# A change to a kernel

A Trainium2 kernel in raw Bass. Each change is traced through the code before it is run; then its result is given, and at the end why.

## The inputs

From the reference program:

~~~python
kernel_name = 'mk_audio_tower_d1_tok_audfeat512_r4_7a560d'
~~~

The reference program's inputs, by name, type and shape:

~~~text
x: float32 [8, 750, 128]
L0_tok_W: float32 [128, 640]
L0_tok_b: float32 [128]
L0_tok_gamma: float32 [128]
L0_tok_beta: float32 [128]
L0_attn_Wq: float32 [128, 128]
L0_attn_bq: float32 [128]
L0_attn_Wk: float32 [128, 128]
L0_attn_bk: float32 [128]
L0_ffn_pos_w: float32 [128, 1, 3]
L0_ffn_pos_b: float32 [128]
L0_ffn_qkv_w: float32 [384, 128]
L0_ffn_qkv_b: float32 [384]
L0_ffn_wo_w: float32 [128, 128]
L0_ffn_wo_b: float32 [128]
~~~

## The kernel

This version passes the check below. Parts that the changes do not touch are left out, as marked.

~~~python
from contextlib import ExitStack
import concourse.bass as bass
from concourse import mybir
P = 128
F32 = mybir.dt.float32
BF16 = mybir.dt.bfloat16
ALU = mybir.AluOpType
ACT = mybir.ActivationFunctionType
AX = mybir.AxisListType
STEPS = 48
FIRST, LAST_PERIOD = 8, 56
START = 0
S0_AT = ((10, "G"), (14, "F"), (18, "F"), (22, "F"), (26, "F"), (29, "F"))
S1_AT = ((11, "F"), (14, "G"), (18, "G"), (22, "G"), (26, "G"), (29, "G"))
MAX_AT = ((12, "b"), (16, "a"), (20, "a"), (24, "a"), (28, "a"), (31, "a"))
EXP_AT = (12, 16, 20, 24, 28, 31)
P_AT = (13, 17, 21, 25, 30, 32)
A_AT = (16, 20, 24, 28, 31, 34)
Y_AT = A_AT[-1] + 2
FRONT = {(1, "F"): "h_rows0", (1, "G"): "h_rows1", (7, "F"): "xn_cols0", (8, "G"): "xn_cols1",
         (8, "F"): "q0", (9, "F"): "k0", (9, "G"): "q1", (10, "F"): "k1",
         (Y_AT + 2, "F"): "y_cols0", (Y_AT + 2, "G"): "y_cols1", (Y_AT + 5, "F"): "qh0", (Y_AT + 5, "G"): "qh1",
         (Y_AT + 6, "F"): "kh0", (Y_AT + 6, "G"): "kh1", (Y_AT + 8, "F"): "v0", (Y_AT + 9, "F"): "v1"}
for _t in range(6):
    for _at, _name in ((S0_AT[_t], "S0"), (S1_AT[_t], "S1"), ((P_AT[_t], "F"), "P0"), ((P_AT[_t], "G"), "P1"),
                       ((A_AT[_t], "F"), "A0")):
        assert _at not in FRONT
        FRONT[_at] = f"{_name}.{_t}"
END = {(48, "F"): "o_rows0", (48, "G"): "o_rows1", (50, "F"): "o_rows2", (51, "F"): "o_rows3",
       (53, "F"): "o_cols0", (53, "G"): "o_cols1", (54, "F"): "out0", (54, "G"): "out1"}
GROUP = 3
LANE = 32
VALUES_AT = 3
NEEDS = {"q0": "xn_cols0", "k0": "xn_cols0", "q1": "xn_cols1", "k1": "xn_cols1", "S0.0": "k0", "S1.0": "k1",
         "out0": "o_cols0", "out1": "o_cols1"} | {f"A0.{_t}": f"P1.{_t}" for _t in range(6)}
SLOT = {name: slot for (_, slot), name in (FRONT | END).items()}
def in_turn(jobs):
    return {name: n for n, (_, name) in enumerate(sorted(jobs.items()))}
TURN = END | {(j if j >= FIRST else j + STEPS, slot): name for (j, slot), name in FRONT.items()}
EARLY = {name for (j, _), name in FRONT.items() if j < FIRST}
assert len(TURN) == len(FRONT) + len(END) and all(j < STEPS - 1 for j, _ in FRONT)
FRONT_NO, TURN_NO, END_NO = in_turn(FRONT), in_turn(TURN), in_turn(END)
def jobs_since(name, slot=None, first_front=False):
    if first_front:
        return FRONT_NO[name] - FRONT_NO[NEEDS[name]]
    turn = list(TURN_NO)
    found = []
    for jobs in ([turn + turn] + ([turn + list(END_NO)] if name in END_NO else [])):
        at = len(jobs) - 1 - jobs[::-1].index(name)
        found += [at - n for n in range(at) if (SLOT[jobs[n]] == slot if slot else jobs[n] == NEEDS[name])]
    return min(found)
def audio_tower_kernel(nc: bass.Bass, x, tok_W, tok_b, tok_gamma, tok_beta, attn_Wq, attn_bq, attn_Wk, attn_bk,
                       pos_w, pos_b, qkv_w, qkv_b, wo_w, wo_b, out):
    B, T, C = x.shape
    TAPS = tok_W.shape[1] // C
    N = T - TAPS + 1
    H2 = N // 2
    NT = -(-N // P)
    NP = NT * P
    LAST = N - (NT - 1) * P
    XR = T // NT
    HEADS = 8
    D = C // HEADS
    DA = D + 1
    SCALE = float(C) ** -0.5
    EPS = 1e-5
    WEIGHT_LOADS = 14
    TPB = HEADS * NT
    GPH = NT // GROUP
    VW = HEADS * DA + LANE - DA
    BIG = float(2.0 ** 80)
    assert TPB == STEPS and N == 2 * H2 and XR * NT == T and C == P and H2 <= 512 and NT == 6 and B % 2 == 0
    PAIRS = ((0, 0), (0, 1), (0, 2), (1, 0), (1, 1), (2, 0))
    RQ = len(PAIRS) * D
    NF, NE = len(FRONT), len(END)
    qk_parts = nc.dram_tensor("qk_parts", [B, 2, 3, C, NP], BF16, kind="Internal").ap()
    def front_no(fb, name):
        if first(fb):
            return FRONT_NO[name]
        return (NF + NE) * fb + len(EARLY) + TURN_NO[name] - (NF + NE if name in EARLY else 0)
    def end_no(b, name):
        place = END_NO[name] if isinstance(b, int) and b == B - 1 else TURN_NO[name]
        return (NF + NE) * b + NF + len(EARLY) + NE + place
    def first(fb):
        return isinstance(fb, int) and fb == 0
    with ExitStack() as ctx:
        def sb(name, shape, dt=F32):
            return ctx.enter_context(nc.sbuf_tensor(name, shape, dt))
        def sem(name):
            return ctx.enter_context(nc.semaphore(name))
        pair = [ctx.enter_context(nc.psum_tensor(f"pair{i}", [P, 2, 512], F32)) for i in range(4)]
        ident = sb("ident", [P, P])
        ident_bf = sb("ident_bf", [P, P], BF16)
# ... lines 94 to 148 left out
        parts = sb("parts", [P, 2, 3, NP], BF16)
        v_rows = sb("v_rows", [P, NT, P])
        v_aug = sb("v_aug", [P, NT, VW])
        stack = sb("stack", [P, 2, 2, NP], BF16)
        top_a = sb("top_a", [P, 2, 8])
        top_b = sb("top_b", [P, 2, 8])
        rest = sb("rest", [P, 2, H2])
        shift = sb("shift", [P, 2, RQ + 2], BF16)
        pen = sb("pen", [P, 2, NP], BF16)
        wT = sb("wT", [P, 2, NT, GROUP, P])
        o_heads = sb("o_heads", [GROUP * LANE, GPH, HEADS, P])
        o_raw = sb("o_raw", [P, NT, HEADS * DA])
        o_inv = sb("o_inv", [P, NT, HEADS])
# ... lines 162 to 205 left out
        s_k01_stored = sem("k_parts_0_and_1_in_dram")
        s_k2_stored = sem("k_part_2_in_dram")
        s_seen = sem("parts_seen")
        s_v = sem("values_ready")
        s_stack = [sem(f"stack{u}_loaded") for u in range(2)]
        s_sc = sem("scores_ready")
        s_ta = sem("top_a_found")
        s_rest = sem("rest_ready")
        s_tb = sem("top_b_found")
        s_shift = sem("shift_ready")
        s_ones = sem("constant_rows_set")
        s_shift1 = sem("shift_part1")
        s_row = sem("shift_row")
        s_rowc = sem("shift_row_in_stack")
        s_pen = sem("penalty_ready")
        s_st = sem("masked_scoresT")
        s_wT = sem("weightsT_ready")
        s_pv = sem("head_output")
        s_o = sem("head_output_in_sbuf")
        s_oinv = sem("o_inverse")
        s_on = sem("o_normalised")
        s_res = sem("result_ready")
        s_out = sem("result_stored")
        def halves(ap):
            return ap.rearrange("p (h n) -> p h n", h=2)
        def stored(w, part):
            return (s_q_stored, 48) if w == 0 else (s_k01_stored, 32) if part < 2 else (s_k2_stored, 16)
        def parts_free(eng, w, part, fb):
            if not first(fb):
                sem, each = stored(w, part)
                eng.wait_ge(sem, each * fb)
        def copied(eng, number):
            eng.wait_ge(s_drain, number + 1)
        def periods(eng_period, eng):
            for j in range(START, TPB):
                eng_period(-1, j, front=0)
            for j in range(FIRST):
                eng_period(0, j, front=1)
            with eng.Fori(0, B - 1) as b:
                for j in range(FIRST, LAST_PERIOD):
                    eng_period(b, j, front=b + 1 + j // TPB)
            for j in range(FIRST, LAST_PERIOD):
                eng_period(B - 1, j, front=None)
        def begun(b):
            return not (isinstance(b, int) and b < 0)
        def steps(b, j, lag):
            i = j - lag
            if isinstance(b, int) and (b < 0 or (b == 0 and i < 0) or (b == B - 1 and i >= TPB)):
                return None, None
            return i, b * TPB + i
        def job_at(b, j, slot, front):
            if front is not None and (j % TPB, slot) in FRONT:
                name = FRONT[j % TPB, slot]
                return name, front, front_no(front, name)
            if begun(b) and (j, slot) in END:
                return END[j, slot], b, end_no(b, END[j, slot])
            if isinstance(b, int) and b == 0 and (j + TPB, slot) in END:
                return "none", None, end_no(-1, END[j + TPB, slot])
            return None, None, None
        def front_before(b, j, front):
            return B if isinstance(b, int) and b == B - 1 and j == FIRST else front
        def job_bank(b, name):
            if not begun(b):
                return pair[FRONT_NO[name] // 2 % 2][:, FRONT_NO[name] % 2, :], 4
            return pair[3][:, "FG".index(SLOT[name]), :], jobs_since(name, slot=SLOT[name])
        def groups(b, j, lag):
            i, n = steps(b, j, lag)
            if i is None or i % GROUP != GROUP - 1:
                return None, None
            return i, b * (TPB // GROUP) + i // GROUP
        def apart(ins):
            return ins.wait_op(s_id0, 2, "sem-ge")
        block = ctx.enter_context(nc.Block())
# ... lines 279 to 302 left out
            def store_parts(fb):
                for part, ready, each in ((0, s_p1, 2), (1, s_p2, 1), (2, s_p3, 1)):
                    for w in range(2):
                        sp.wait_ge(ready, each * (2 * fb + w + 1))
                        sp.dma_start(qk_parts[fb, w, part], parts[:, w, part, :]).then_inc(stored(w, part)[0], 16)
# ... lines 308 to 312 left out
                def wait_stored(w, part):
                    if h % HEADS == 0:
                        sem, each = stored(w, part)
                        sp.wait_ge(sem, each * (fb + 1))
                        sp.sem_inc(s_seen, 1)
# ... lines 318 to 328 left out
            def batch(b):
                for h in range(2, HEADS):
                    load_stack(b, h)
                if not isinstance(b, int):
                    store_parts(b + 1)
                    load_stack(b, HEADS)
                    load_stack(b, HEADS + 1)
                sp.wait_ge(s_res, 2 * b + 2)
                sp.dma_start(out[b, 0:(NT - 1) * P, :].rearrange("(t p) c -> p t c", p=P), res[:, 0:NT - 1, :]
                             ).then_inc(s_out, 16)
                sp.dma_start(out[b, (NT - 1) * P:N, :], res[0:LAST, NT - 1, :]).then_inc(s_out, 16)
# ... lines 340 to 351 left out
        def _(pool):
# ... lines 353 to 386 left out
            def front_ops(j, fb):
                for ln, at in ((0, 5), (1, Y_AT)):
                    if j == at:
                        pool.wait_ge(s_lmv, NT * (2 * fb + ln + 1))
                        apart(nc.gpsimd.tensor_scalar(ln_ve[:], ln_mv[:, :, 1], EPS, None, ALU.add)).then_inc(s_lve, 1)
                        pool.wait_ge(s_lve, 2 * fb + ln + 1)
                        nc.gpsimd.tensor_tensor(ln_pow[:], ln_ve[:], neg_half[:], ALU.pow).then_inc(s_lpow, 1)
                        pool.wait_ge(s_lpow, 2 * fb + ln + 1)
                        nc.gpsimd.tensor_tensor(ln_rstd[:], ln_pow[:], real[:], ALU.mult).then_inc(s_lrs, 1)
                if j - 1 in A_AT:
                    t = A_AT.index(j - 1)
                    copied(pool, front_no(fb, f"A0.{t}"))
                    nc.gpsimd.tensor_tensor(h2[:, t, :], att[:], h1[:, t, :], ALU.add).then_inc(s_h2, 1)
                if j == Y_AT + 3:
                    pool.wait_ge(s_h2, NT * fb + NT)
                    for t in range(NT):
                        nc.gpsimd.tensor_tensor(hT[:, fb, P * t:P * (t + 1)], h2[:, t, :], wob_row[:], ALU.add
                                                ).then_inc(s_resid, 1)
                for w, name, at in ((1, "kh1", Y_AT + 7), (0, "qh1", Y_AT + 6)):
                    if j == at:
                        copied(pool, front_no(fb, name))
                        nc.gpsimd.tensor_tensor(rem[:, w, :], qf[:, w, :], parts[:, w, 0, 0:N], ALU.subtract
                                                ).then_inc(s_rem, 1)
                    if j == at + 2:
                        pool.wait_ge(s_rem, 2 * fb + w + 1)
                        pool.wait_ge(s_p2, 2 * fb + w + 1)
                        parts_free(pool, w, 2, fb)
                        nc.gpsimd.tensor_tensor(parts[:, w, 2, 0:N], rem[:, w, :], parts[:, w, 1, 0:N], ALU.subtract
                                                ).then_inc(s_p3, 1)
            def values(fb):
                copied(pool, front_no(fb, "v1"))
                nc.gpsimd.tensor_tensor(v_aug[:, :, 0:HEADS * DA].rearrange("p t (h d) -> p t h d", d=DA)[:, :, :, 0:D],
                                        v_rows[:].rearrange("p t (h d) -> p t h d", d=D),
                                        vb_row[:].rearrange("p (h d) -> p h d", d=D).unsqueeze(1).broadcast_to(
                                            [P, NT, HEADS, D]), ALU.add).then_inc(s_v, 1)
            def period(b, j, front):
                i, n = steps(b, j, 1)
                if i is not None:
                    s = i % 2
                    pool.wait_ge(s_ta, n + 1)
                    if not (isinstance(b, int) and b == 0 and i < 2):
                        pool.wait_ge(s_row, n - 1)
                    apart(nc.gpsimd.tensor_copy(shift[:, s, RQ:RQ + 1], top_a[:, s, 0:1])).then_inc(s_shift1, 1)
                    pool.wait_ge(s_shift1, n + 1)
                    nc.gpsimd.tensor_tensor(shift[:, s, RQ + 1:RQ + 2], top_a[:, s, 0:1], shift[:, s, RQ:RQ + 1],
                                            ALU.subtract).then_inc(s_shift, 1)
                if front is not None:
                    front_ops(j % TPB, front)
                if j == TPB + VALUES_AT and not (isinstance(b, int) and b == B - 1):
                    pool.wait_ge(s_pv, (TPB // GROUP) * (b + 1))
                    values(b + 1)
                if isinstance(b, int) and b == 0 and j == VALUES_AT:
                    values(0)
                if begun(b) and j == 52:
                    pool.wait_ge(s_oinv, b + 1)
                    nc.gpsimd.tensor_tensor(o_n[:].rearrange("p t h d -> p (t h) d"),
                                            o_raw[:].rearrange("p t (h d) -> p (t h) d", d=DA)[:, :, 0:D],
                                            o_inv[:].rearrange("p t h -> p (t h)").unsqueeze(2).broadcast_to(
                                                [P, NT * HEADS, D]), ALU.mult).then_inc(s_on, 1)
                if begun(b) and j in (55,):
                    copied(pool, end_no(b, "out1"))
                    pool.wait_ge(s_out, 32 * b + 16)
                    for f in range(2):
                        nc.gpsimd.tensor_tensor(res[:, 3 * f:3 * f + 3, :].rearrange("p t c -> p (t c)"),
                                                proj[:, 3 * f:3 * f + 3, :].rearrange("p t c -> p (t c)"),
                                                hT[:, b, 3 * P * f:3 * P * (f + 1)], ALU.add).then_inc(s_res, 1)
            periods(period, pool)
        @block.tensor
        def _(pe):
            def mm(o, l, r, start=True, stop=True):
                return nc.tensor.matmul(o, lhsT=l, rhs=r, start=start, stop=stop, skip_group_check=True)
            pe.wait_ge(s_w_tok, 32)
            pe.wait_ge(s_id, 3)
            for c in range(TAPS):
                last = nc.tensor.transpose(pair[0][:, c // 3, P * (c % 3):P * (c % 3 + 1)], W_rows[:, c, :], ident[:])
            last.then_inc(s_wt, 1)
            pe.wait_ge(s_wc, 2)
            def tok(p, first):
                for u in range(2):
# ... lines 466 to 468 left out
                    for t in range(NT):
                        last = nc.tensor.transpose(pair[u][:, t // 3, XR * (t % 3):XR * (t % 3 + 1)],
                                                   x_sb[0:XR, u, t, :], ident[0:XR, 0:XR])
                    last.then_inc(s_xps, 1)
                for u in range(2):
                    pe.wait_ge(s_xT, 2 * p + u + 1)
                    if not first:
                        pe.wait_ge(s_h, 2 * p + u - 1)
                    for f in range(2):
                        for c in range(TAPS):
                            last = mm(pair[2 + u][:, f, 0:H2], W_cols[:, c, :], xT[:, u, H2 * f + c:H2 * f + c + H2],
                                      c == 0, c == TAPS - 1)
                    last.then_inc(s_conv, 1)
            tok(0, True)
            with pe.Fori(1, B // 2) as p:
# ... lines 484 to 487 left out
            for j in range(3):
                nc.tensor.transpose(pair[1][:, 0, P * j:P * (j + 1)], qkv_rows[:, j, :], ident[:])
            nc.tensor.transpose(pair[1][:, 1, 0:P], wo_rows[:], ident[:]).then_inc(s_wt, 1)
            pe.wait_ge(s_wc, 4)
            def turn(bank, blocks, src):
                for n, t in enumerate(blocks):
                    last = nc.tensor.transpose(bank[:, P * n:P * (n + 1)], src(t), ident[:])
                return last
            HALF = (range(0, 3), range(3, NT))
            def job(b, j, slot, front):
                name, fb, number = job_at(b, j, slot, front)
                if name is None:
                    return
                if name == "none":
                    pe.wait_ge(s_full, number)
                    pe.sem_inc(s_full, 1)
                    return
                kind = name.split(".")[0][:-1]
                bank, back = job_bank(b, name)
                i, _ = steps(b, j, 4)
                if slot == "G" and i is not None and not (isinstance(b, int) and b == 0 and i < GROUP - 1):
                    pe.wait_ge(s_o, b * (TPB // GROUP) + (i + 1) // GROUP)
                if name in NEEDS:
                    back = min(back, jobs_since(name, first_front=not begun(b)))
                if not isinstance(number, int) or number >= back:
                    pe.wait_ge(s_drain, number - back + 1)
                half = int(name.split(".")[0][-1])
                t = int(name.split(".")[1]) if "." in name else None
                tokens = slice(H2 * half, H2 * (half + 1))
                if kind == "h_rows":
                    pe.wait_ge(s_hb, fb + 1)
                    last = turn(bank, HALF[half], lambda t: hb[:, P * t:P * (t + 1)])
                elif kind == "xn_cols":
                    pe.wait_ge(s_xn, NT * fb + 3 * half + 3)
                    last = turn(bank, HALF[half], lambda t: xn[:, t, :])
                elif kind == "q":
                    last = mm(bank[:, 0:H2], Wq_sb[:], xnT[:, tokens])
                elif kind == "k":
                    last = mm(bank[:, 0:H2], Wk_sb[:], xnT[:, tokens])
                elif kind == "S":
                    last = mm(bank[:, 0:H2], qT[:, P * t:P * (t + 1)], kT[:, tokens])
                elif kind == "P":
                    pe.wait_ge(s_prob, NT * fb + t + 1)
                    last = turn(bank, HALF[half], lambda j: prob[:, P * j:P * (j + 1)])
                elif kind == "A":
                    for k in range(NT):
                        last = mm(bank[:, 0:P], probT[:, k, :], xn[:, k, :], k == 0, k == NT - 1)
                elif kind == "y_cols":
                    pe.wait_ge(s_yn, NT * fb + 3 * half + 3)
                    last = turn(bank, HALF[half], lambda t: yn[:, t, :])
                elif kind in ("qh", "kh"):
                    pe.wait_ge(s_y2, fb + 1)
                    last = mm(bank[:, 0:H2], qkv_cols[:, ("qh", "kh").index(kind), :], y2T[:, tokens])
                elif kind == "v":
                    for n, k in enumerate(HALF[half]):
                        last = mm(bank[:, P * n:P * (n + 1)], y2T[:, P * k:P * (k + 1)], qkv_cols[:, 2, :])
                elif kind == "o_rows":
                    h0, g = 4 * (half // GPH), half % GPH
                    pe.wait_ge(s_o, (TPB // GROUP) * fb + GPH * (h0 + 3) + g + 1)
                    for m in range(4):
                        last = nc.tensor.transpose(bank[:, GROUP * LANE * m:GROUP * LANE * (m + 1)],
                                                   o_heads[:, g, h0 + m, :], ident[0:GROUP * LANE, 0:GROUP * LANE])
                elif kind == "o_cols":
                    pe.wait_ge(s_on, fb + 1)
                    last = turn(bank, HALF[half], lambda t: o_n[:, t, :, :].rearrange("p h d -> p (h d)"))
                elif kind == "out":
                    for n, k in enumerate(HALF[half]):
                        last = mm(bank[:, P * n:P * (n + 1)], oT[:, P * k:P * (k + 1)], wo_cols[:])
                last.then_inc(s_full, 1)
            def period(b, j, front):
                i, n = steps(b, j, 0)
                if i is not None:
                    s, u = i % 2, (i // NT) % 2
                    if i % NT == 0:
                        pe.wait_ge(s_stack[u], 96 * (b * (HEADS // 2) + i // (2 * NT) + 1))
                    if isinstance(b, int) and b == 0 and i == 0:
                        pe.wait_ge(s_ones, 2)
                        pe.wait_ge(s_drain, NF)
                    if not (isinstance(b, int) and b == 0 and i < 2):
                        pe.wait_ge(s_pen, n - 1)
                    for f in range(2):
                        last = mm(pair[s][:, f, 0:H2], stack[0:RQ, u, 0, P * (i % NT):P * (i % NT + 1)],
                                  stack[0:RQ, u, 1, H2 * f:H2 * (f + 1)])
                    last.then_inc(s_sc, 1)
                i, n = steps(b, j, 2)
                if i is not None:
                    s, u = i % 2, (i // NT) % 2
                    pe.wait_ge(s_rowc, n + 1)
                    pe.wait_ge(s_pen, n + 1)
                    if not (isinstance(b, int) and b == 0 and i < 1):
                        pe.wait_ge(s_wT, n)
                    for f in range(2):
                        o = pair[2][:, f, :]
                        for k in range(3):
                            keys = slice(P * (3 * f + k), P * (3 * f + k + 1))
                            dst = o[:, P * k:P * (k + 1)]
                            mm(dst, stack[0:RQ + 2, u, 1, keys], stack[0:RQ + 2, u, 0, P * (i % NT):P * (i % NT + 1)],
                               True, False)
                            last = mm(dst, pen[:, s, keys], neg_big[:], False, True)
                    last.then_inc(s_st, 1)
                i, n = steps(b, j, 1)
                if i is not None:
                    pe.wait_ge(s_shift, n + 1)
                    pe.wait_ge(s_rest, n + 1)
                    mm(pair[i % 2][0:RQ + 2, 0, 3 * P:4 * P], shift[:, i % 2, :], ident_bf[:]).then_inc(s_row, 1)
                job(b, j, "F", front)
                job(b, j, "G", front)
                i, n = groups(b, j, 3)
                if i is not None:
                    h = (i // NT) % HEADS
                    if i % TPB == GROUP - 1:
                        pe.wait_ge(s_v, b + i // TPB + 1)
                    pe.wait_ge(s_wT, b * TPB + i + 1)
                    if not (isinstance(b, int) and b == 0 and i < GROUP):
                        pe.wait_ge(s_o, n)
                    name, _, number = job_at(b, j - 1, "G", front_before(b, j, front))
                    if name is not None:
                        copied(pe, number)
                    for k in range(NT):
                        for m in range(GROUP):
                            last = mm(pair[3][LANE * m:LANE * (m + 1), 1, 3 * P:4 * P],
                                      v_aug[:, k, DA * h:DA * h + LANE],
                                      wT[:, (i // GROUP) % 2, k, m, :], k == 0, k == NT - 1)
                    last.then_inc(s_pv, 1)
            periods(period, pe)
        @block.scalar
        def _(act):
            act.wait_ge(s_wt, 1)
            nc.scalar.activation(W_cols[:, 0:3, :], pair[0][:, 0, 0:3 * P], ACT.Copy).then_inc(s_wc, 1)
            nc.scalar.activation(W_cols[:, 3:TAPS, :], pair[0][:, 1, 0:(TAPS - 3) * P], ACT.Copy).then_inc(s_wc, 1)
            def tok(p, first):
                for u in range(2):
                    act.wait_ge(s_xps, 2 * p + u + 1)
                    if not first:
                        act.wait_ge(s_conv, 2 * p + u - 1)
                    nc.scalar.activation(halves(xT[:, u, :]), pair[u][:, :, 0:T // 2], ACT.Copy).then_inc(s_xT, 1)
                for u in range(2):
                    act.wait_ge(s_conv, 2 * p + u + 1)
                    nc.scalar.activation(halves(hT[:, 2 * p + u, 0:N]), pair[2 + u][:, :, 0:H2], ACT.Relu,
                                         bias=vec[:, 0:1]).then_inc(s_h, 1)
            tok(0, True)
            with act.Fori(1, B // 2) as p:
                tok(p, False)
            act.wait_ge(s_wt, 2)
            nc.scalar.activation(qkv_cols[:], pair[1][:, 0, 0:3 * P], ACT.Copy).then_inc(s_wc, 1)
            nc.scalar.activation(wo_cols[:], pair[1][:, 1, 0:P], ACT.Copy).then_inc(s_wc, 1)
            act.wait_ge(s_bn, 1)
            act.wait_ge(s_small, 3)
            act.wait_ge(s_mem, 13)
            act.wait_ge(s_ones, 2)
            def copy_out(b, j, slot, front):
# ... lines 639 to 688 left out
                elif kind == "o_rows":
                    h0, g = 4 * (half // GPH), half % GPH
                    if half == 0 and not (isinstance(fb, int) and fb == 0):
                        act.wait_ge(s_on, fb)
                    ins = nc.scalar.activation(
                        o_raw[:, GROUP * g:GROUP * (g + 1), DA * h0:DA * (h0 + 4)].rearrange("p t (h d) -> p t h d", d=DA),
                        wide.rearrange("p (h t d) -> p t h d", t=GROUP, d=LANE)[:, :, :, 0:DA], ACT.Copy)
                elif kind == "o_cols":
                    ins = nc.scalar.activation(oT[:, at:at + width], wide, ACT.Copy)
                elif kind == "out":
                    ins = nc.scalar.activation(proj[:, tiles, :], wide, ACT.Copy)
                ins.then_inc(s_drain, 1)
            def period(b, j, front):
                i, n = steps(b, j, 2)
                if i is not None:
                    act.wait_ge(s_row, n + 1)
                    nc.scalar.activation(stack[RQ:RQ + 2, (i // NT) % 2, 0, P * (i % NT):P * (i % NT + 1)],
                                         pair[i % 2][RQ:RQ + 2, 0, 3 * P:4 * P], ACT.Copy).then_inc(s_rowc, 1)
                i, n = steps(b, j, 2)
                if i is not None:
                    s = i % 2
                    act.wait_ge(s_tb, n + 1)
                    if not (isinstance(b, int) and b == 0 and i < 2):
                        act.wait_ge(s_st, n - 1)
                    nc.scalar.activation(halves(pen[:, s, 0:N]), pair[s][:, :, 0:H2], ACT.Relu,
                                         bias=top_b[:, s, 7:8], scale=-1.0).then_inc(s_pen, 1)
                i, n = groups(b, j, 4)
                if i is not None:
                    act.wait_ge(s_pv, n + 1)
                    nc.scalar.activation(o_heads[:, (i // GROUP) % GPH, (i // NT) % HEADS, :],
                                         pair[3][0:GROUP * LANE, 1, 3 * P:4 * P], ACT.Copy).then_inc(s_o, 1)
                copy_out(b, j - 1, "F", front_before(b, j, front))
                i, n = steps(b, j, 3)
                if i is not None:
                    act.wait_ge(s_st, n + 1)
                    if i % GROUP == 0 and not (isinstance(b, int) and b == 0 and i < 2 * GROUP):
                        act.wait_ge(s_pv, b * (TPB // GROUP) + i // GROUP - 1)
                    nc.scalar.activation(wT[:, (i // GROUP) % 2, :, i % GROUP, :].rearrange("p (f k) q -> p f k q", f=2),
                                         pair[2][:, :, 0:3 * P].rearrange("p f (k q) -> p f k q", q=P),
                                         ACT.Exp).then_inc(s_wT, 1)
                copy_out(b, j - 1, "G", front_before(b, j, front))
                if front is not None and j % TPB == START:
                    nc.scalar.activation(hb[:, 0:N], hT[:, front, 0:N], ACT.Identity, bias=bn_bias[:],
                                         scale=bn_scale[:]).then_inc(s_hb, 1)
                if front is not None and j % TPB in EXP_AT:
                    t = EXP_AT.index(j % TPB)
                    act.wait_ge(s_nmax, NT * front + t + 1)
                    if not (first(front) and t == 0):
                        act.wait_ge(s_rinv, NT * front + t)
                    nc.scalar.activation(prob[:, 0:N], att_sc[:], ACT.Exp, bias=neg_max[:],
                                         accum_out=row_sum[:]).then_inc(s_prob, 1)
                if front is not None and j == Y_AT + 3:
                    copied(act, front_no(front, "y_cols1"))
                    nc.scalar.activation(y2a[:], yT[:, 1:N + 1], ACT.Identity, bias=vec[:, 5:6],
                                         scale=posw1[:]).then_inc(s_y2a, 1)
            periods(period, act)
        @block.vector
        def _(dve):
            nc.vector.memset(stack[RQ:RQ + 2, :, 1, :], -1.0).then_inc(s_ones, 1)
            nc.vector.memset(hT[:, B, 0:N], 0.0).then_inc(s_ones, 1)
            with dve.Fori(0, B // 2) as p:
                for u in range(2):
                    dve.wait_ge(s_h, 2 * p + u + 1)
                    for f in range(2):
                        nc.vector.bn_stats(stats[:, 2 * p + u, f, :], hT[:, 2 * p + u, H2 * f:H2 * (f + 1)]
                                           ).then_inc(s_bst, 1)
            dve.wait_ge(s_bst, 2 * B)
            nc.vector.bn_aggr(tok_mv[:], stats[:].rearrange("p b f s -> p (b f s)")).then_inc(s_bagg, 1)
            dve.wait_ge(s_bagg, 1)
            nc.vector.tensor_scalar(tok_ve[:], tok_mv[:, 1:2], EPS, None, ALU.add).then_inc(s_bagg, 1)
            dve.wait_ge(s_bpow, 1)
            dve.wait_ge(s_w, 16 * WEIGHT_LOADS)
            nc.vector.tensor_tensor(bn_scale[:], tok_rstd[:], vec[:, 1:2], ALU.mult).then_inc(s_bagg, 1)
            dve.wait_ge(s_bagg, 3)
            nc.vector.tensor_tensor(bn_tmp[:], tok_mv[:, 0:1], bn_scale[:], ALU.mult).then_inc(s_bagg, 1)
            dve.wait_ge(s_bagg, 4)
            nc.vector.tensor_tensor(bn_bias[:], vec[:, 2:3], bn_tmp[:], ALU.subtract).then_inc(s_bn, 1)
            dve.wait_ge(s_small, 3)
            def front_ops(j, slot, fb):
                at = j, slot
                for ln, src, stats_at, mv_at in (
                        (0, h1, {(2, "b"): (0,), (3, "a"): (1,), (3, "b"): (2,), (4, "a"): (3,), (4, "b"): (4,), (5, "a"): (5,)},
                         {(3, "a"): (0,), (3, "b"): (1,), (4, "a"): (2,), (4, "b"): (3,), (5, "a"): (4,), (5, "b"): (5,)}),
                        (1, h2, {(A_AT[t] + 1, "b"): (t,) for t in range(NT)},
                         {(A_AT[t] + 2, "a"): (t,) for t in range(NT)})):
                    for t in stats_at.get(at, ()):
                        if ln == 0:
                            if t in (0, 3):
                                copied(dve, front_no(fb, f"h_rows{t // 3}"))
                        else:
                            dve.wait_ge(s_h2, NT * fb + t + 1)
                        nc.vector.bn_stats(ln_stats[:, t, :], src[:, t, :]).then_inc(s_lst, 1)
                    for t in mv_at.get(at, ()):
                        dve.wait_ge(s_lst, NT * (2 * fb + ln) + t + 1)
                        apart(nc.vector.bn_aggr(ln_mv[:, t, :], ln_stats[:, t, :])).then_inc(s_lmv, 1)
                for ln, src, dst, out_at, done in (
                        (0, h1, xn, {(6, "a"): (0,), (6, "b"): (1,), (7, "a"): (2,), (7, "b"): (3,), (8, "a"): (4,),
                                      (8, "b"): (5,)}, s_xn),
                        (1, h2, yn, {(Y_AT + 1, "a"): (0, 1), (Y_AT + 1, "b"): (2, 3), (Y_AT + 2, "a"): (4, 5)}, s_yn)):
                    for t in out_at.get(at, ()):
                        if t == 0:
                            dve.wait_ge(s_lmv, NT * (2 * fb + ln + 1))
                            dve.wait_ge(s_lrs, 2 * fb + ln + 1)
                        nc.vector.tensor_scalar(dst[:, t, :], src[:, t, :], ln_mv[:, t, 0:1],
                                                ln_rstd[:, t:t + 1], ALU.subtract, ALU.mult).then_inc(done, 1)
                if at in MAX_AT:
                    t = MAX_AT.index(at)
                    copied(dve, front_no(fb, f"S1.{t}"))
                    nc.vector.tensor_reduce(neg_max[:], att_sc[:], AX.X, ALU.max, negate=True).then_inc(s_nmax, 1)
                if slot == "a" and j - 1 in EXP_AT:
                    t = EXP_AT.index(j - 1)
                    dve.wait_ge(s_prob, NT * fb + t + 1)
                    nc.vector.reciprocal(row_inv[:, t % 2:t % 2 + 1], row_sum[:]).then_inc(s_rinv, 1)
                if at == (Y_AT + 4, "a"):
                    dve.wait_ge(s_y2a, fb + 1)
                    nc.vector.scalar_tensor_tensor(y2b[:], yT[:, 0:N], posw[:, 0:1], y2a[:], ALU.mult, ALU.add
                                                   ).then_inc(s_y2b, 1)
                if at == (Y_AT + 4, "b"):
                    dve.wait_ge(s_y2b, fb + 1)
                    nc.vector.scalar_tensor_tensor(y2T[:, 0:N], yT[:, 2:N + 2], posw[:, 2:3], y2b[:],
                                                   ALU.mult, ALU.add).then_inc(s_y2, 1)
                for w, at_w in ((0, (Y_AT + 8, "a")), (1, (Y_AT + 9, "a"))):
                    if at == at_w:
                        dve.wait_ge(s_rem, 2 * fb + w + 1)
                        parts_free(dve, w, 1, fb)
                        nc.vector.tensor_copy(parts[:, w, 1, 0:N], rem[:, w, :]).then_inc(s_p2, 1)
            def period(b, j, front):
                i, n = steps(b, j, 1)
                started = not (isinstance(b, int) and b == 0 and i is not None and i < 2)
                if i is not None:
                    s = i % 2
                    scores = pair[s][:, :, 0:H2]
                    dve.wait_ge(s_sc, n + 1)
                    if started:
                        dve.wait_ge(s_shift, n - 1)
                    apart(nc.vector.max(top_a[:, s, :], scores)).then_inc(s_ta, 1)
                if front is not None:
                    front_ops(j % TPB, "a", front)
                if begun(b) and j == 52:
                    copied(dve, end_no(b, "o_rows3"))
                    nc.vector.reciprocal(o_inv[:].rearrange("p t h -> p (t h)"),
                                         o_raw[:].rearrange("p t (h d) -> p (t h) d", d=DA)[:, :, D]
                                         ).then_inc(s_oinv, 1)
                if i is not None:
                    dve.wait_ge(s_ta, n + 1)
                    apart(nc.vector.match_replace(rest[:], top_a[:, s, :], scores, -3.0e38)).then_inc(s_rest, 1)
                if front is not None:
                    front_ops(j % TPB, "b", front)
                if i is not None:
                    dve.wait_ge(s_rest, n + 1)
                    if started:
                        dve.wait_ge(s_pen, n - 1)
                    apart(nc.vector.max(top_b[:, s, :], rest[:])).then_inc(s_tb, 1)
            periods(period, dve)
_INS = ['x', 'L0_tok_W', 'L0_tok_b', 'L0_tok_gamma', 'L0_tok_beta', 'L0_attn_Wq', 'L0_attn_bq', 'L0_attn_Wk',
        'L0_attn_bk', 'L0_ffn_pos_w', 'L0_ffn_pos_b', 'L0_ffn_qkv_w', 'L0_ffn_qkv_b', 'L0_ffn_wo_w', 'L0_ffn_wo_b']
_OUTS = [((8, 746, 128), 'float32')]
def kernel(**inputs):
    import numpy as _np
# ... lines 848 to 852 left out
    for name in _INS:
        a = _np.ascontiguousarray(inputs[name])
        arrays[f"in_{name}_dram"] = a
        args.append(nc.dram_tensor(f"in_{name}_dram", a.shape, _mybir.dt.from_np(a.dtype), kind="ExternalInput").ap())
    for i, (shape, dtype) in enumerate(_OUTS):
        dt = _mybir.dt.from_np(_np.dtype(dtype))
        args.append(nc.dram_tensor(f"out_{i}_dram", shape, dt, kind="ExternalOutput").ap())
# ... lines 860 to 864 left out
~~~

## The check

Each version is built for the chip and then run in the instruction-level simulator with its race detector on. The run must end, and the outputs must be finite and agree with the reference within bounds. A version can fail by a data race, a semaphore race, a deadlock, NaN or inf, wrong values, a read of memory that it has not written, or a refusal by the build. The simulator fills memory that was never written with NaN and refuses most reads of bytes that still belong to an earlier tile.

## Change 1, to the kernel above

~~~diff
--- before.py
+++ after.py
@@ -8,17 +8,17 @@
 ACT = mybir.ActivationFunctionType
 AX = mybir.AxisListType
 STEPS = 48
-FIRST, LAST_PERIOD = 8, 56
+FIRST, LAST_PERIOD = 9, 57
 START = 0
-S0_AT = ((10, "G"), (14, "F"), (18, "F"), (22, "F"), (26, "F"), (29, "F"))
-S1_AT = ((11, "F"), (14, "G"), (18, "G"), (22, "G"), (26, "G"), (29, "G"))
+S0_AT = ((11, "F"), (14, "F"), (18, "F"), (22, "F"), (26, "F"), (29, "F"))
+S1_AT = ((11, "G"), (14, "G"), (18, "G"), (22, "G"), (26, "G"), (29, "G"))
 MAX_AT = ((12, "b"), (16, "a"), (20, "a"), (24, "a"), (28, "a"), (31, "a"))
 EXP_AT = (12, 16, 20, 24, 28, 31)
 P_AT = (13, 17, 21, 25, 30, 32)
 A_AT = (16, 20, 24, 28, 31, 34)
 Y_AT = A_AT[-1] + 2
-FRONT = {(1, "F"): "h_rows0", (1, "G"): "h_rows1", (7, "F"): "xn_cols0", (8, "G"): "xn_cols1",
-         (8, "F"): "q0", (9, "F"): "k0", (9, "G"): "q1", (10, "F"): "k1",
+FRONT = {(1, "F"): "h_rows0", (1, "G"): "h_rows1", (8, "F"): "xn_cols0", (8, "G"): "xn_cols1",
+         (9, "F"): "q0", (9, "G"): "k0", (10, "F"): "q1", (10, "G"): "k1",
          (Y_AT + 2, "F"): "y_cols0", (Y_AT + 2, "G"): "y_cols1", (Y_AT + 5, "F"): "qh0", (Y_AT + 5, "G"): "qh1",
          (Y_AT + 6, "F"): "kh0", (Y_AT + 6, "G"): "kh1", (Y_AT + 8, "F"): "v0", (Y_AT + 9, "F"): "v1"}
 for _t in range(6):
@@ -26,11 +26,12 @@
                        ((A_AT[_t], "F"), "A0")):
         assert _at not in FRONT
         FRONT[_at] = f"{_name}.{_t}"
-END = {(48, "F"): "o_rows0", (48, "G"): "o_rows1", (50, "F"): "o_rows2", (51, "F"): "o_rows3",
-       (53, "F"): "o_cols0", (53, "G"): "o_cols1", (54, "F"): "out0", (54, "G"): "out1"}
+END = {(48, "F"): "o_rows0", (48, "G"): "o_rows1", (50, "F"): "o_rows2", (52, "G"): "o_rows3",
+       (54, "F"): "o_cols0", (54, "G"): "o_cols1", (55, "F"): "out0", (55, "G"): "out1"}
 GROUP = 3
 LANE = 32
-VALUES_AT = 3
+VALUES_AT = 4
+COPIES = 4
 NEEDS = {"q0": "xn_cols0", "k0": "xn_cols0", "q1": "xn_cols1", "k1": "xn_cols1", "S0.0": "k0", "S1.0": "k1",
          "out0": "o_cols0", "out1": "o_cols1"} | {f"A0.{_t}": f"P1.{_t}" for _t in range(6)}
 SLOT = {name: slot for (_, slot), name in (FRONT | END).items()}
@@ -152,7 +153,8 @@
         stack = sb("stack", [P, 2, 2, NP], BF16)
         top_a = sb("top_a", [P, 2, 8])
         top_b = sb("top_b", [P, 2, 8])
-        rest = sb("rest", [P, 2, H2])
+        sc = sb("sc", [P, COPIES, N])
+        rest = sb("rest", [P, 2, N])
         shift = sb("shift", [P, 2, RQ + 2], BF16)
         pen = sb("pen", [P, 2, NP], BF16)
         wT = sb("wT", [P, 2, NT, GROUP, P])
@@ -209,6 +211,7 @@
         s_v = sem("values_ready")
         s_stack = [sem(f"stack{u}_loaded") for u in range(2)]
         s_sc = sem("scores_ready")
+        s_copied = sem("scores_in_sbuf")
         s_ta = sem("top_a_found")
         s_rest = sem("rest_ready")
         s_tb = sem("top_b_found")
@@ -226,6 +229,8 @@
         s_on = sem("o_normalised")
         s_res = sem("result_ready")
         s_out = sem("result_stored")
+        scores_ps, masked_ps, jobs_ps = pair[0], pair[1], pair[2]
+        heads_ps, row_ps = pair[3][:, 0, 0:P], pair[3][:, 1, 0:P]
         def halves(ap):
             return ap.rearrange("p (h n) -> p h n", h=2)
         def stored(w, part):
@@ -267,7 +272,7 @@
         def job_bank(b, name):
             if not begun(b):
                 return pair[FRONT_NO[name] // 2 % 2][:, FRONT_NO[name] % 2, :], 4
-            return pair[3][:, "FG".index(SLOT[name]), :], jobs_since(name, slot=SLOT[name])
+            return jobs_ps[:, "FG".index(SLOT[name]), :], jobs_since(name, slot=SLOT[name])
         def groups(b, j, lag):
             i, n = steps(b, j, lag)
             if i is None or i % GROUP != GROUP - 1:
@@ -430,6 +435,14 @@
                     pool.wait_ge(s_shift1, n + 1)
                     nc.gpsimd.tensor_tensor(shift[:, s, RQ + 1:RQ + 2], top_a[:, s, 0:1], shift[:, s, RQ:RQ + 1],
                                             ALU.subtract).then_inc(s_shift, 1)
+                i, n = steps(b, j, 2)
+                if i is not None:
+                    s = i % 2
+                    pool.wait_ge(s_tb, n + 1)
+                    if not (isinstance(b, int) and b == 0 and i < 2):
+                        pool.wait_ge(s_st, n - 1)
+                    apart(nc.gpsimd.tensor_tensor(pen[:, s, 0:N], sc[:, i % COPIES, :],
+                                                  top_b[:, s, 7:8].broadcast_to([P, N]), ALU.is_lt)).then_inc(s_pen, 1)
                 if front is not None:
                     front_ops(j % TPB, front)
                 if j == TPB + VALUES_AT and not (isinstance(b, int) and b == B - 1):
@@ -437,13 +450,13 @@
                     values(b + 1)
                 if isinstance(b, int) and b == 0 and j == VALUES_AT:
                     values(0)
-                if begun(b) and j == 52:
+                if begun(b) and j == 53:
                     pool.wait_ge(s_oinv, b + 1)
                     nc.gpsimd.tensor_tensor(o_n[:].rearrange("p t h d -> p (t h) d"),
                                             o_raw[:].rearrange("p t (h d) -> p (t h) d", d=DA)[:, :, 0:D],
                                             o_inv[:].rearrange("p t h -> p (t h)").unsqueeze(2).broadcast_to(
                                                 [P, NT * HEADS, D]), ALU.mult).then_inc(s_on, 1)
-                if begun(b) and j in (55,):
+                if begun(b) and j == 56:
                     copied(pool, end_no(b, "out1"))
                     pool.wait_ge(s_out, 32 * b + 16)
                     for f in range(2):
@@ -504,9 +517,6 @@
                     return
                 kind = name.split(".")[0][:-1]
                 bank, back = job_bank(b, name)
-                i, _ = steps(b, j, 4)
-                if slot == "G" and i is not None and not (isinstance(b, int) and b == 0 and i < GROUP - 1):
-                    pe.wait_ge(s_o, b * (TPB // GROUP) + (i + 1) // GROUP)
                 if name in NEEDS:
                     back = min(back, jobs_since(name, first_front=not begun(b)))
                 if not isinstance(number, int) or number >= back:
@@ -557,19 +567,19 @@
             def period(b, j, front):
                 i, n = steps(b, j, 0)
                 if i is not None:
-                    s, u = i % 2, (i // NT) % 2
+                    u = (i // NT) % 2
                     if i % NT == 0:
                         pe.wait_ge(s_stack[u], 96 * (b * (HEADS // 2) + i // (2 * NT) + 1))
                     if isinstance(b, int) and b == 0 and i == 0:
                         pe.wait_ge(s_ones, 2)
                         pe.wait_ge(s_drain, NF)
-                    if not (isinstance(b, int) and b == 0 and i < 2):
-                        pe.wait_ge(s_pen, n - 1)
+                    if not (isinstance(b, int) and b == 0 and i < 1):
+                        pe.wait_ge(s_copied, n)
                     for f in range(2):
-                        last = mm(pair[s][:, f, 0:H2], stack[0:RQ, u, 0, P * (i % NT):P * (i % NT + 1)],
+                        last = mm(scores_ps[:, f, 0:H2], stack[0:RQ, u, 0, P * (i % NT):P * (i % NT + 1)],
                                   stack[0:RQ, u, 1, H2 * f:H2 * (f + 1)])
                     last.then_inc(s_sc, 1)
-                i, n = steps(b, j, 2)
+                i, n = steps(b, j, 3)
                 if i is not None:
                     s, u = i % 2, (i // NT) % 2
                     pe.wait_ge(s_rowc, n + 1)
@@ -577,7 +587,7 @@
                     if not (isinstance(b, int) and b == 0 and i < 1):
                         pe.wait_ge(s_wT, n)
                     for f in range(2):
-                        o = pair[2][:, f, :]
+                        o = masked_ps[:, f, :]
                         for k in range(3):
                             keys = slice(P * (3 * f + k), P * (3 * f + k + 1))
                             dst = o[:, P * k:P * (k + 1)]
@@ -585,14 +595,15 @@
                                True, False)
                             last = mm(dst, pen[:, s, keys], neg_big[:], False, True)
                     last.then_inc(s_st, 1)
-                i, n = steps(b, j, 1)
+                i, n = steps(b, j, 2)
                 if i is not None:
                     pe.wait_ge(s_shift, n + 1)
-                    pe.wait_ge(s_rest, n + 1)
-                    mm(pair[i % 2][0:RQ + 2, 0, 3 * P:4 * P], shift[:, i % 2, :], ident_bf[:]).then_inc(s_row, 1)
+                    if not (isinstance(b, int) and b == 0 and i < 1):
+                        pe.wait_ge(s_rowc, n)
+                    mm(row_ps[0:RQ + 2, :], shift[:, i % 2, :], ident_bf[:]).then_inc(s_row, 1)
                 job(b, j, "F", front)
                 job(b, j, "G", front)
-                i, n = groups(b, j, 3)
+                i, n = groups(b, j, 4)
                 if i is not None:
                     h = (i // NT) % HEADS
                     if i % TPB == GROUP - 1:
@@ -600,12 +611,9 @@
                     pe.wait_ge(s_wT, b * TPB + i + 1)
                     if not (isinstance(b, int) and b == 0 and i < GROUP):
                         pe.wait_ge(s_o, n)
-                    name, _, number = job_at(b, j - 1, "G", front_before(b, j, front))
-                    if name is not None:
-                        copied(pe, number)
                     for k in range(NT):
                         for m in range(GROUP):
-                            last = mm(pair[3][LANE * m:LANE * (m + 1), 1, 3 * P:4 * P],
+                            last = mm(heads_ps[LANE * m:LANE * (m + 1), :],
                                       v_aug[:, k, DA * h:DA * h + LANE],
                                       wT[:, (i // GROUP) % 2, k, m, :], k == 0, k == NT - 1)
                     last.then_inc(s_pv, 1)
@@ -699,33 +707,32 @@
                     ins = nc.scalar.activation(proj[:, tiles, :], wide, ACT.Copy)
                 ins.then_inc(s_drain, 1)
             def period(b, j, front):
-                i, n = steps(b, j, 2)
-                if i is not None:
-                    act.wait_ge(s_row, n + 1)
-                    nc.scalar.activation(stack[RQ:RQ + 2, (i // NT) % 2, 0, P * (i % NT):P * (i % NT + 1)],
-                                         pair[i % 2][RQ:RQ + 2, 0, 3 * P:4 * P], ACT.Copy).then_inc(s_rowc, 1)
-                i, n = steps(b, j, 2)
-                if i is not None:
-                    s = i % 2
-                    act.wait_ge(s_tb, n + 1)
-                    if not (isinstance(b, int) and b == 0 and i < 2):
-                        act.wait_ge(s_st, n - 1)
-                    nc.scalar.activation(halves(pen[:, s, 0:N]), pair[s][:, :, 0:H2], ACT.Relu,
-                                         bias=top_b[:, s, 7:8], scale=-1.0).then_inc(s_pen, 1)
-                i, n = groups(b, j, 4)
-                if i is not None:
-                    act.wait_ge(s_pv, n + 1)
-                    nc.scalar.activation(o_heads[:, (i // GROUP) % GPH, (i // NT) % HEADS, :],
-                                         pair[3][0:GROUP * LANE, 1, 3 * P:4 * P], ACT.Copy).then_inc(s_o, 1)
-                copy_out(b, j - 1, "F", front_before(b, j, front))
+                i, n = steps(b, j, 0)
+                if i is not None:
+                    act.wait_ge(s_sc, n + 1)
+                    if not (isinstance(b, int) and b == 0 and i < COPIES):
+                        act.wait_ge(s_pen, n - COPIES + 1)
+                    nc.scalar.activation(halves(sc[:, i % COPIES, :]), scores_ps[:, :, 0:H2], ACT.Copy
+                                         ).then_inc(s_copied, 1)
                 i, n = steps(b, j, 3)
                 if i is not None:
                     act.wait_ge(s_st, n + 1)
                     if i % GROUP == 0 and not (isinstance(b, int) and b == 0 and i < 2 * GROUP):
                         act.wait_ge(s_pv, b * (TPB // GROUP) + i // GROUP - 1)
                     nc.scalar.activation(wT[:, (i // GROUP) % 2, :, i % GROUP, :].rearrange("p (f k) q -> p f k q", f=2),
-                                         pair[2][:, :, 0:3 * P].rearrange("p f (k q) -> p f k q", q=P),
+                                         masked_ps[:, :, 0:3 * P].rearrange("p f (k q) -> p f k q", q=P),
                                          ACT.Exp).then_inc(s_wT, 1)
+                i, n = steps(b, j, 2)
+                if i is not None:
+                    act.wait_ge(s_row, n + 1)
+                    nc.scalar.activation(stack[RQ:RQ + 2, (i // NT) % 2, 0, P * (i % NT):P * (i % NT + 1)],
+                                         row_ps[RQ:RQ + 2, :], ACT.Copy).then_inc(s_rowc, 1)
+                copy_out(b, j - 1, "F", front_before(b, j, front))
+                i, n = groups(b, j, 5)
+                if i is not None:
+                    act.wait_ge(s_pv, n + 1)
+                    nc.scalar.activation(o_heads[:, (i // GROUP) % GPH, (i // NT) % HEADS, :],
+                                         heads_ps[0:GROUP * LANE, :], ACT.Copy).then_inc(s_o, 1)
                 copy_out(b, j - 1, "G", front_before(b, j, front))
                 if front is not None and j % TPB == START:
                     nc.scalar.activation(hb[:, 0:N], hT[:, front, 0:N], ACT.Identity, bias=bn_bias[:],
@@ -813,32 +820,37 @@
                         parts_free(dve, w, 1, fb)
                         nc.vector.tensor_copy(parts[:, w, 1, 0:N], rem[:, w, :]).then_inc(s_p2, 1)
             def period(b, j, front):
+                def started(i, count):
+                    return not (isinstance(b, int) and b == 0 and i < count)
                 i, n = steps(b, j, 1)
-                started = not (isinstance(b, int) and b == 0 and i is not None and i < 2)
-                if i is not None:
-                    s = i % 2
-                    scores = pair[s][:, :, 0:H2]
-                    dve.wait_ge(s_sc, n + 1)
-                    if started:
+                if i is not None:
+                    dve.wait_ge(s_copied, n + 1)
+                    if started(i, 2):
                         dve.wait_ge(s_shift, n - 1)
-                    apart(nc.vector.max(top_a[:, s, :], scores)).then_inc(s_ta, 1)
+                        dve.wait_ge(s_rest, n - 1)
+                    apart(nc.vector.max(top_a[:, i % 2, :], sc[:, i % COPIES, :])).then_inc(s_ta, 1)
                 if front is not None:
                     front_ops(j % TPB, "a", front)
-                if begun(b) and j == 52:
+                if begun(b) and j == 53:
                     copied(dve, end_no(b, "o_rows3"))
                     nc.vector.reciprocal(o_inv[:].rearrange("p t h -> p (t h)"),
                                          o_raw[:].rearrange("p t (h d) -> p (t h) d", d=DA)[:, :, D]
                                          ).then_inc(s_oinv, 1)
-                if i is not None:
-                    dve.wait_ge(s_ta, n + 1)
-                    apart(nc.vector.match_replace(rest[:], top_a[:, s, :], scores, -3.0e38)).then_inc(s_rest, 1)
+                i, n = steps(b, j, 2)
+                if i is not None:
+                    dve.wait_ge(s_rest, n + 1)
+                    if started(i, 2):
+                        dve.wait_ge(s_pen, n - 1)
+                    apart(nc.vector.max(top_b[:, i % 2, :], rest[:, i % 2, :])).then_inc(s_tb, 1)
                 if front is not None:
                     front_ops(j % TPB, "b", front)
-                if i is not None:
-                    dve.wait_ge(s_rest, n + 1)
-                    if started:
-                        dve.wait_ge(s_pen, n - 1)
-                    apart(nc.vector.max(top_b[:, s, :], rest[:])).then_inc(s_tb, 1)
+                i, n = steps(b, j, 1)
+                if i is not None:
+                    dve.wait_ge(s_ta, n + 1)
+                    if started(i, 2):
+                        dve.wait_ge(s_tb, n - 1)
+                    apart(nc.vector.match_replace(rest[:, i % 2, :], top_a[:, i % 2, :], sc[:, i % COPIES, :], -3.0e38)
+                          ).then_inc(s_rest, 1)
             periods(period, dve)
 _INS = ['x', 'L0_tok_W', 'L0_tok_b', 'L0_tok_gamma', 'L0_tok_beta', 'L0_attn_Wq', 'L0_attn_bq', 'L0_attn_Wk',
         'L0_attn_bk', 'L0_ffn_pos_w', 'L0_ffn_pos_b', 'L0_ffn_qkv_w', 'L0_ffn_qkv_b', 'L0_ffn_wo_w', 'L0_ffn_wo_b']
~~~

### Trace

1. Hunks in diff order.
 - Constants: window `FIRST, LAST_PERIOD` becomes 9, 57; `S0_AT[0]`/`S1_AT[0]` become 11F/11G and the other S0 stay on F, S1 on G; xn, q, k jobs move; `o_rows3` 52G, `o_cols` 54, `out` 55; `VALUES_AT` 4; `COPIES` 4.
 - SBUF: new `sc` [P,4,N]; `rest` becomes [P,2,N]. Semaphore `s_copied` is new.
 - PSUM: `scores_ps` pair 0, `masked_ps` pair 1, `jobs_ps` pair 2, `heads_ps` pair 3 bank 0, `row_ps` pair 3 bank 1.
 - Pool: writes `pen` by `is_lt` at lag 2; o_n at 53, res at 56.
 - PE: scores wait `s_copied`; masked lag 3, row lag 2, heads lag 4; two waits for the shared G bank removed.
 - ACT: copies scores at lag 0, exp lag 3, row lag 2, heads lag 5; no longer writes `pen`.
 - DVE: reads `sc`, order is top_a(j-1), top_b(j-2), match_replace(j-1); reciprocal at 53.

2. Shapes. The output gives N = 746, H2 = 373, NP = 768. `sc` takes 4·746·4 = 11936 bytes and `rest` grows from 2984 to 5968, so growth is 14920 bytes per partition. Part of the allocations is not printed, so the total cannot be formed exactly. The visible names with plausible sizes for the others land well below 208 KiB.

3. Do job keys collide? S at 11,14,18,22,26,29 on F and G; P at 13,17,21,25,30,32; A on F at 16,20,24,28,31,34; the rest at 1,8,9,10,38,41,42,44,45. END keys 48F,48G,50F,52G,54,55 against the shifted early keys 49F,49G,56F,56G: all distinct, so the `len(TURN)` assertion holds.

4. Job numbering. `EARLY` is now h_rows0/1 and xn_cols0/1, four names. In batch 0, periods 0 to 8, the "none" places are 0F,0G,2F,4G,6F,6G,7F,7G: eight, which is NE. The first has number len(EARLY)+TURN_NO = 4+(NF-4) = NF, the next free count. After period 8 the total is NF+NE+4; `front_no(1, first regular name)` gives (NF+NE)+4+0. Equal. The final window starts at (NF+NE)·7+NF+4+NE, which is `end_no`'s base. The last `copy_out` is at j = 56 for 55G, inside the window. At j = 9 of the last batch `front_before` returns B, so xn_cols of the dummy front are drained.

5. Data needs with the new order (h0,h1,xn0,xn1,q0,k0,q1,k1,S0.0,S1.0). q0 backs 2 to xn0. k0 on G backs 2 to xn1. q1 needs xn1 at distance 3, and slot F makes it 2, later than needed. k1 waits for k0. S0.0 has k0 at 3 and q1 at 2, so qT is covered; S1.0 waits for k1. In the first front the distances are q0 2, k0 3, q1 3, k1 4, the needed jobs exactly; k0 reads tokens 0..372, inside the 384 of xn_cols0.

6. `sc` slots. Copy n writes n%4 after `s_pen >= n-3`, so pens through n-4 are done. Pen n-4 waited on top_b n-4, which waited on `s_rest` n-4, which waited on `s_ta`. All three readers of the slot are finished. 48 is divisible by 4, so the slot agrees across batches. Copy 0..3 skip the wait with nothing earlier in the slot.

7. Other pairs of buffers. top_a n waits `s_shift`, `s_rest` ≥ n-1, covering both readers of n-2. match_replace n waits `s_tb >= n-1`: top_b n-2 has read `rest`. top_b n waits `s_pen >= n-1`. pen n waits `s_st >= n-1`: masked n-2 has read it. shift n waits `s_row >= n-1`. Each names the previous user of its half.

8. PSUM. scores n waits `s_copied >= n`; copy n-1 is the sole reader left, since DVE now reads SBUF. Masked n waits `s_wT >= n`. Row n waits `s_rowc >= n`, so its 98-partition write over four quadrants cannot meet the ACT read. Heads wait `s_o`. The removed `s_o` and `copied` waits on PE guarded heads against G jobs in pair 3 bank 1; those now sit in pair 3 bank 0 and pair 2 bank 1, so no bank is shared. The front-0 jobs in pairs 0 and 1 are closed by `pe.wait_ge(s_drain, NF)` before scores 0. The token phase's ACT reads of pairs 2 and 3 precede those drains on ACT's strict FIFO.

9. Deadlock, steady period j. PE scores j needs copy j-1 from ACT j-1. Masked j-3 needs rowc j-3 (ACT j-1), pen j-3 (Pool j-1), exp j-4 (ACT j-1). Row j-2 needs shift j-2 (Pool j-1). ACT j needs scores j, masked j-3 and row j-2, all before the jobs on PE, and pen j-4. DVE j needs copy j-1, its own earlier results, shift j-3 and pens of j-4 or before. Pool j needs top_a j-1 and top_b j-2 from DVE j. No edge leads back.
 At j = 0..3 the None returns drop the missing parts; the first pen is i = 0 at j = 2, after top_b 0.

10. Batch boundary. Period 52G: o_rows3 waits `s_o` = 16fb+16. Group i = 47 has heads at PE 51 and its copy at ACT 52, before which ACT needs only PE 52's scores, masked and row, issued ahead of the job, and pen 48 from Pool 50. Period 53: ACT drains o_rows3, DVE takes the reciprocal before top_b 51, Pool then writes pen 51, does its LN work and o_n. ACT 53 needs pen 49 directly and, through masked 50, pen 50 from Pool 52: no loop. o_cols at PE 54 waits `s_on`. out at 55, drained at ACT 56, res at Pool 56 after it.

11. Values. Pool 52 waits `s_pv` ≥ 16(b+1), posted at PE 51. The next batch's first heads, i = 50, run at PE 54 and wait `s_v`. Batch 0 gets `values(0)` at j = 4 and its first heads at 6. wT group g waits for heads g-2, posted at period 3g, before ACT 3g+3.

12. Did ACT lose an ordering when it stopped waiting on `s_tb`? prob is protected because copy_out of P1.4 at ACT 31 precedes exp 5; row_sum by `s_rinv`; o_raw by `s_on`; att_sc by exp's `s_nmax`. The front-0 window never had `s_tb` waits, so reuse inside a front did not rest on them; reuse between fronts is ordered through `s_pen` once ACT waits on it, from copy 4 of batch 0 on, and before that rests on ACT's other waits. The waits in `copy_out` and `load_stack` are left out and are not guessed at. The `pen` padding and `shift` zeros: ACT waits `s_mem` 13 first, and PE waits on `s_rowc` from ACT before reading pen and on `s_shift` from Pool before reading shift, so they stay ordered.

13. Meaning of pen. Before, relu(t16-s)·(-big); now 1.0 where s < t16. With a penalty of about 2^80 both give weight 0 after exp, and s equal to t16 stays unmasked in both. 1.0 is exact in bf16. The fp32 copy hands DVE and Pool the same scores. A padded query row of equal scores gives 0, finite.

14. Legality. Pool now reads `sc` and `top_b` in SBUF and writes `pen` in SBUF; no PSUM operand. The Trainium skill (GPSIMD Engine Reference) lists an elementwise two-input op there, in fp32; it does not say which compare ops the build accepts, so `is_lt` with a bf16 output is a small open point. ACT writes `halves(sc[...])`, [P,2,373], from a matching PSUM view.

15. Weighing. No failure was found on any traced path. The riskiest new access is the ACT overwrite of an `sc` slot read by two engines, closed by `act.wait_ge(s_pen, n - COPIES + 1)`. What remains open is the SBUF total, the compare on Pool and unseen lines. The forecast is a pass.

Verdict before the run: it passes the check (chance of passing: 84 in 100).

### Result

The version was refused by the build.

~~~text
AssertionError: tensor_tensor on nc.gpsimd: is_lt with in0 dt.float32, in1 dt.float32 and out dt.bfloat16 has no Pool-engine datapath: with a floating-point out the Pool engine runs only pow, or add, subtract and mult on floating-point inputs (neuron-cc: NCC_IBIR766 "the Pool engine only supports pow/add/subtract/mult for float TensorTensor", or NCC_IXCG966 / NCC_IXCG083 when in0 is a 32- or 64-bit integer); use nc.vector.tensor_tensor
  line 356, in audio_tower_kernel: @block.gpsimd
  line 466, in _: periods(period, pool)
  line 248, in periods: eng_period(0, j, front=1)
  line 444, in period: apart(nc.gpsimd.tensor_tensor(pen[:, s, 0:N], sc[:, i % COPIES, :],
~~~

## Trying a fix

The build refuses `tensor_tensor` on `nc.gpsimd` with `is_lt`, fp32 inputs and a bf16 output: with a floating-point output Pool runs only pow, add, subtract and mult. The line is the new `pen` write in Pool's `period`, first emitted for batch 0 at j = 2. Step 14 left this compare open without deciding it. The other printed Pool `tensor_tensor` calls use only the four allowed operations. A repair needs a legal compare, or another legal way to form `pen`, with the `s_tb`, `s_st` and `s_pen` order kept. No single allowed Pool operation forms the comparison. DVE has it, takes the threshold as a per-partition scalar, and already reads `sc` and writes `top_b`. It also keeps `pen` off ACT, which the change intended.

~~~diff
--- before.py
+++ after.py
@@ -436,12 +436,4 @@
                     nc.gpsimd.tensor_tensor(shift[:, s, RQ + 1:RQ + 2], top_a[:, s, 0:1], shift[:, s, RQ:RQ + 1],
                                             ALU.subtract).then_inc(s_shift, 1)
-                i, n = steps(b, j, 2)
-                if i is not None:
-                    s = i % 2
-                    pool.wait_ge(s_tb, n + 1)
-                    if not (isinstance(b, int) and b == 0 and i < 2):
-                        pool.wait_ge(s_st, n - 1)
-                    apart(nc.gpsimd.tensor_tensor(pen[:, s, 0:N], sc[:, i % COPIES, :],
-                                                  top_b[:, s, 7:8].broadcast_to([P, N]), ALU.is_lt)).then_inc(s_pen, 1)
                 if front is not None:
                     front_ops(j % TPB, front)
@@ -852,4 +844,11 @@
                     apart(nc.vector.match_replace(rest[:, i % 2, :], top_a[:, i % 2, :], sc[:, i % COPIES, :], -3.0e38)
                           ).then_inc(s_rest, 1)
+                i, n = steps(b, j, 2)
+                if i is not None:
+                    dve.wait_ge(s_tb, n + 1)
+                    if started(i, 2):
+                        dve.wait_ge(s_st, n - 1)
+                    apart(nc.vector.tensor_scalar(pen[:, i % 2, 0:N], sc[:, i % COPIES, :], top_b[:, i % 2, 7:8], None,
+                                                  ALU.is_lt)).then_inc(s_pen, 1)
             periods(period, dve)
 _INS = ['x', 'L0_tok_W', 'L0_tok_b', 'L0_tok_gamma', 'L0_tok_beta', 'L0_attn_Wq', 'L0_attn_bq', 'L0_attn_Wk',
~~~

DVE writes `pen` j-2 at the end of period j, after its own `top_b`. It waits for masked scores j-4 from PE j-1, which need `pen` j-4 from DVE j-2, so no loop forms. The counts of `s_pen` are unchanged and still close the reuse of `sc` and `top_b`; `s_st` still closes that of `pen`. No space is added. The main risk is a second fault hidden behind the refusal, in unseen waits or the SBUF total. A pass is likely. Chance of passing: 80 in 100.

The patched version passed the check.

The run confirms that the build accepts the compare on DVE and that the moved waits keep the check's order and values; the patched version was not run on a chip. The patch cures the fault. It gives up the placement on Pool: DVE now also carries this pass, behind its other work, and waits there for PE's masked scores. ACT is another place: the kernel before change 1 made `pen` there with `ACT.Relu`, and in the changed kernel that instruction could read `sc` instead of PSUM. The refusal speaks of `tensor_tensor` alone, so the statement before the run that no single allowed Pool operation forms the comparison is shown only for that instruction; another form on Pool was not tried.

## Why change 1 failed

The deciding rule comes from the message: `tensor_tensor` on Pool has its own list of operations for a floating-point output, and a comparison is not on it. Before change 1 the scalar engine made `pen` with `ACT.Relu`, `bias=top_b[:, s, 7:8]` and `scale=-1.0`, straight from PSUM, so Pool was not asked to make this comparison.

On a chip. The build refuses this version, so no program exists and nothing reaches a chip.

The trace in hindsight. Step 14 went wrong. It named the right operation and called `is_lt` with a bf16 output "a small open point". Step 15 then forecast a pass over it. The existence of a two-input elementwise form on Pool was let stand as enough for `is_lt`. Its memory check on SBUF operands was right but did not test the operation.

The printed code offered a warning. Every printed Pool `tensor_tensor` of the passing kernel uses `ALU.add`, `ALU.subtract`, `ALU.mult` or `ALU.pow`, and change 1 brings the first printed comparison to that engine. That does not prove a refusal, but it made this the riskiest new instruction, above the `sc` slot that step 15 named.

The job numbers in steps 4 and 5 recount correctly, as do the slot waits in steps 6 and 7. No second fault showed once the compare had moved to DVE and the patched version ran.

To carry over. When a change moves work to Pool, check the exact `tensor_tensor` operation together with its input and output dtypes, not only that the operands are in SBUF. By the message, a floating-point output allows only `pow`, or add, subtract and mult on floating-point inputs.
